# A change to a kernel

A Trainium2 kernel in Tile. Each change is traced through the code before it is run; then its result is given, and at the end why.

## The inputs

From the reference program:

~~~python
kernel_name = 'mk_seq_postln_d1_jaxref_r4_00c25b'
~~~

The reference program's inputs, by name, type and shape:

~~~text
L0_attn_hidden_states: float32 [8, 1024, 256]
L0_attn_Wq: float32 [256, 256]
L0_attn_bq: float32 [256]
L0_attn_Wk: float32 [256, 256]
L0_attn_bk: float32 [256]
L0_attn_Wv: float32 [256, 256]
L0_attn_bv: float32 [256]
L0_attn_Wo: float32 [256, 256]
L0_attn_bo: float32 [256]
L0_attn_gru_const: float32 [1, 16, 1, 1]
L0_attn_gru_W: float32 [8, 16]
L0_attn_gru_b: float32 [8]
L0_attn_rel_embed: float32 [80, 16]
L0_ffn_Wr: float32 [8, 256]
L0_ffn_W1: float32 [8, 256, 1024]
L0_ffn_b1: float32 [8, 1024]
L0_ffn_W2: float32 [8, 1024, 256]
L0_ffn_b2: float32 [8, 256]
L0_ffn_fw1: float32 [256, 1024]
L0_ffn_fb1: float32 [1024]
L0_ffn_fw2: float32 [1024, 256]
L0_ffn_fb2: float32 [256]
~~~

## The kernel

This version passes the check below. Parts that the changes do not touch are left out, as marked.

~~~python
import math
from contextlib import ExitStack
import numpy as np
import concourse.bass as bass
import concourse.tile as tile
from concourse import mybir
from concourse.masks import make_identity
from concourse._compat import with_exitstack
F32 = mybir.dt.float32
BF16 = mybir.dt.bfloat16
I32 = mybir.dt.int32
F32R = mybir.dt.float32r
# ... lines 13 to 15 left out
PSUM = bass.MemoryType.PSUM
DRAM = bass.MemoryType.DRAM
P = 128
H, D = 16, 16
NG, HG = 4, 4
E = H * D
# ... lines 22 to 24 left out
CH = 512
REACH = 192
NEAR = 2
EDGE = (NEAR + 1) * P - 1
STRIP = 2 * EDGE + 2
WIN = P + 2 * REACH
HALF = P // 2
# ... lines 32 to 35 left out
HP = 2
# ... lines 37 to 43 left out
FULL, GRAN = 3, 256
# ... lines 45 to 83 left out
):
    nc = tc.nc
    B, N, _ = x.shape
    T = B * N
    NI = N // P
    NCH = N // CH
    IPC = CH // P
    NK = E // P
    NF = FF // P
    CAP = capacity(T)
    assert CAP % P == 0 and N % CH == 0
# ... lines 95 to 97 left out
    keep = ctx.enter_context(tc.tile_pool(name="keep", bufs=1))
    dram = ctx.enter_context(tc.tile_pool(name="dram", bufs=1, space=DRAM))
    xd = dram.tile([ROWS, E + META], F32, name="xd")
    yd = dram.tile([FB0 + 1, E], F32, name="yd")
    ident = keep.tile([P, P], F32, name="ident")
    make_identity(nc, ident)
# ... lines 104 to 107 left out
    def layernorm(ypool, ys, outs, tag):
# ... lines 109 to 115 left out
        nc.vector.tensor_scalar(rstd, mv[:, :, 1], EPS, None, ALU.add)
        rs = ypool.tile([P, n], F32, tag=f"rs{tag}", name="rs")
        nc.gpsimd.tensor_tensor(rs, rstd, neghalf[:, :n], ALU.pow)
        for t, (y, o) in enumerate(zip(ys, outs)):
            nc.vector.tensor_scalar(
                o, y, mv[:, t, 0:1], rs[:, t : t + 1], ALU.subtract, ALU.mult
            )
    with ExitStack() as at:
        cst = at.enter_context(tc.tile_pool(name="cst", bufs=1))
        perb = at.enter_context(tc.tile_pool(name="perb", bufs=2))
        once = at.enter_context(tc.tile_pool(name="once", bufs=1))
        work = at.enter_context(tc.tile_pool(name="work", bufs=2))
        rt = at.enter_context(tc.tile_pool(name="rt", bufs=1))
        ps_s = at.enter_context(tc.tile_pool(name="ps_s", bufs=2, space=PSUM))
        ps_m = at.enter_context(tc.tile_pool(name="ps_m", bufs=1, space=PSUM))
        ps_x = at.enter_context(tc.tile_pool(name="ps_x", bufs=1, space=PSUM))
        ps_o = at.enter_context(tc.tile_pool(name="ps_o", bufs=1, space=PSUM))
# ... lines 133 to 148 stand in the diff
                    "(t p) e -> p t e", p=P
                ),
# ... lines 151 to 156 stand in the diff
        nc.sync.dma_start(
            out=gb_ld.rearrange("p g o -> p (g o)"), in_=gru_b.to_broadcast([P, 8])
        )
        gw_ld = cst.tile([P, 2, 4], F32, name="gw_ld")
        nc.sync.dma_start(out=gw_ld.rearrange("p g o -> p (g o)"), in_=gru_w)
        gc_sb = cst.tile([P, H], F32, name="gc_sb")
        nc.sync.dma_start(out=gc_sb, in_=gru_c.to_broadcast([P, H]))
        wq_sb = cst.tile([P, NK, E], F32, name="wq_sb")
        wk_sb = cst.tile([P, NK, E], F32, name="wk_sb")
        bq_sb = cst.tile([P, NK], F32, name="bq_sb")
        bk_sb = cst.tile([P, NK], F32, name="bk_sb")
        for sb, src in ((wk_sb, wk), (wq_sb, wq)):
            for k in range(NK):
                nc.scalar.dma_start(
                    out=sb[:, k, :].rearrange("p (h d) -> p h d", d=D),
                    in_=src[k * P : (k + 1) * P, :].rearrange("p (h w) -> p h w", w=32)[
                        :, :, :D
                    ],
                )
        for h in range(H):
            k, r = divmod(h * D, P)
            nc.scalar.dma_start(
                out=bk_sb[r : r + D, k : k + 1],
                in_=kcl[8:9, h * 32 : h * 32 + D].rearrange("o d -> d o"),
            )
            nc.scalar.dma_start(
                out=bq_sb[r : r + D, k : k + 1],
                in_=bq[(h % HG) * 32 : (h % HG) * 32 + D, h // HG : h // HG + 1],
            )
        wv_sb = cst.tile([P, NK, E], F32, name="wv_sb")
        wr_sb = cst.tile([P, NK, NE], F32, name="wr_sb")
        wo_sb = cst.tile([P, NK, E], F32, name="wo_sb")
        bo_sb = cst.tile([P, E], F32, name="bo_sb")
        bv_sb = cst.tile([P, E], F32, name="bv_sb")
        def later_weights():
            for sb, src in ((wv_sb, wv), (wr_sb, wr)):
                nc.sync.dma_start(out=sb, in_=src.rearrange("(k p) m -> p k m", p=P))
            nc.sync.dma_start(out=bv_sb, in_=bv.to_broadcast([P, E]))
            nc.sync.dma_start(out=bo_sb, in_=wo[D : D + 1, :].to_broadcast([P, E]))
            for h in range(H):
                k, r = divmod(h * D, P)
                nc.sync.dma_start(
                    out=wo_sb[r : r + D, k, :], in_=wo[h * 32 : h * 32 + D, :]
                )
        scale = 1.0 / math.sqrt(D)
        nc.vector.tensor_scalar(wq_sb, wq_sb, scale, None, ALU.mult)
        nc.vector.tensor_scalar(bq_sb, bq_sb, scale, None, ALU.mult)
        gs = cst.tile([P, 2], F32, name="gs")
        nc.vector.tensor_reduce(gs, gw_ld, AX.X, ALU.add)
        gb = cst.tile([P, 2], F32, name="gb")
        nc.vector.tensor_reduce(gb, gb_ld, AX.X, ALU.add)
        wg = cst.tile([P, NK, H, 2], F32, name="wg")
        nc.vector.tensor_copy(
            wg.rearrange("p k h g -> p (k h) g"),
            gs.unsqueeze(1).to_broadcast([P, NK * H, 2]),
        )
        for base, sign in ((0, 1), (D - 1, -1)):
            nc.gpsimd.affine_select(
                out=wg, in_=wg, compare_op=ALU.is_ge, fill=0.0, base=base,
                pattern=[[sign * P, NK], [-sign * D, H], [0, 2]], channel_multiplier=sign,
            )
        anti = cst.tile([P, P], F32, name="anti")
        nc.gpsimd.memset(anti, 0.0)
        nc.gpsimd.affine_select(
            out=anti, in_=anti, compare_op=ALU.not_equal, fill=1.0, base=-(P - 1),
# ... lines 222 to 253 left out
        strip = work.tile([H, STRIP], F32, tag="bias", name="strip")
        buckets = bucket_of(np.arange(STRIP) - EDGE)
        cuts = [0, *(np.flatnonzero(np.diff(buckets)) + 1), STRIP]
        for lo, hi in zip(cuts[:-1], cuts[1:]):
# ... lines 258 to 262 left out
        back = work.tile([H, STRIP], F32, tag="bias", name="back")
        for lo, hi in zip(cuts[:-1], cuts[1:]):
# ... lines 265 to 289 left out
        farb = cst.tile([P, 2, H], F32, name="farb")
        for side, bk in enumerate((int(farn[0]), int(far[0]))):
# ... lines 292 to 296 left out
        gd = [dram.tile([H, N], F32, name=f"gd{i}") for i in range(2)]
        qd = [dram.tile([3, E, N], BF16, name=f"qd{i}") for i in range(2)]
        kd = [dram.tile([3, E, N], BF16, name=f"kd{i}") for i in range(2)]
        dd = [dram.tile([3, E, N // 2], BF16, name=f"dd{i}") for i in range(2)]
        fd = [dram.tile([3, NI, H, N], BF16, name=f"fd{i}") for i in range(2)]
# ... lines 302 to 311 left out
        QS = [cst.tile([R_ALL, HP, N], BF16, name=f"qs{i}") for i in range(3)]
        KS = [cst.tile([R_ALL, HP, N], BF16, name=f"ks{i}") for i in range(3)]
        KD = [cst.tile([R_SHIFT, HP, N // 2], BF16, name=f"ks_d{i}") for i in range(2)]
# ... lines 315 to 333 left out
        def clearing():
            for rows in (xd[:, :], yd[1:, :]):
                per, width = rows.shape[0] // P, rows.shape[1]
                spread = rows.rearrange("(p n) e -> p n e", p=P)
                for lo in range(0, per, 4):
                    n = min(4, per - lo)
                    nc.sync.dma_start(
                        out=spread[:, lo : lo + n, :],
                        in_=zero[:, :, :width].to_broadcast([P, n, width]),
                    )
                    for _ in range(4):
                        yield
            nc.sync.dma_start(out=yd[0:1, :], in_=zero[0:1, 0, :E])
        def first_part(n, parts, rest):
            after(n, lambda: nc.scalar.copy(parts[:, 0, :], rest))
            after(n + 1, lambda: nc.gpsimd.tensor_tensor(
                rest, rest, parts[:, 0, :], ALU.subtract
            ))
        def second_part(n, parts, rest):
            after(n, lambda: nc.scalar.copy(parts[:, 1, :], rest))
            after(n + 1, lambda: nc.gpsimd.tensor_tensor(
                parts[:, 2, :], rest, parts[:, 1, :], ALU.subtract
            ))
        class Batch:
            pass
        def first_parts(parts, rest):
            nc.scalar.copy(parts[:, 0, :], rest)
            nc.gpsimd.tensor_tensor(rest, rest, parts[:, 0, :], ALU.subtract)
        def last_parts(parts, rest):
            nc.scalar.copy(parts[:, 1, :], rest)
            nc.gpsimd.tensor_tensor(parts[:, 2, :], rest, parts[:, 1, :], ALU.subtract)
        BANK, HELD, SLOW, FREE, ODD = range(5)
        waiting = []
        def after(n, what):
            waiting.append([n, what])
# ... lines 369 to 372 left out
                waiting.remove(w)
                w[1]()
        def prologue(b, pieces):
            me = batches[b]
            xT = once.tile([P, NK, N], F32, tag="xT", name=f"xT{b}")
            for n in range(NI // 2):
                yield BANK
                pt = bank("pt")
                ptv = pt.rearrange("p (k t n) -> p k t n", k=NK, t=2)
                for k in range(NK):
                    for t in range(2):
                        nc.tensor.transpose(
                            ptv[:, k, t, :], pieces[n][:, t, k * P : (k + 1) * P], ident
                        )
                yield HELD
                nc.scalar.copy(
# ... lines 389 to 539 stand in the diff
            for j in range(0, NI, 2):
                yield BANK
                pv = bank("pv")
                pvv = pv.rearrange("p (j e) -> p j e", j=2)
                for jj in range(2):
                    for k in range(NK):
                        nc.tensor.matmul(
                            pvv[:, jj, :],
                            xT[:, k, (j + jj) * P : (j + jj + 1) * P],
                            wv_sb[:, k, :],
                            start=(k == 0),
                            stop=(k == NK - 1),
                        )
                yield SLOW
                for jj in range(2):
                    nc.vector.tensor_tensor(
                        v[:, j + jj, :, 0:D],
                        pvv[:, jj, :].rearrange("p (h d) -> p h d", h=H),
# ... lines 558 to 564 stand in the diff
                xt[:, t : t + 2, :E], xt[:, t : t + 2, :E],
                bo_sb.unsqueeze(1).to_broadcast([P, 2, E]), ALU.add,
            )
        def epilogue(b, me):
            xt, oD = me.xt, me.oD
            for t in range(0, NI, 2):
                yield BANK
                po = bank("po")
                pov = po.rearrange("p (t e) -> p t e", t=2)
                for tt in range(2):
                    for k in range(NK):
                        nc.tensor.matmul(
                            pov[:, tt, :],
                            oD[:, k, (t + tt) * P : (t + tt + 1) * P],
                            wo_sb[:, k, :],
                            start=(k == 0),
                            stop=(k == NK - 1),
                        )
                yield SLOW
                nc.vector.tensor_tensor(
                    xt[:, t : t + 2, :E], xt[:, t : t + 2, :E], pov, ALU.add
                )
            mv = rt.tile([P, NI, 2], F32, tag="mva", name="mva")
            for t in range(NI):
                if t % 2 == 0:
                    yield FREE
                st = rt.tile([P, 6], F32, tag="sta", name="sta", bufs=2)
                nc.vector.bn_stats(st, xt[:, t, :E])
                nc.vector.bn_aggr(mv[:, t, :], st)
            yield FREE
            rs = rt.tile([P, NI], F32, tag="rsa", name="rsa")
            nc.gpsimd.tensor_tensor(rs, mv[:, :, 1], eps_c, ALU.add)
            nc.gpsimd.tensor_tensor(rs, rs, neghalf, ALU.pow)
            off = rt.tile([P, NI], F32, tag="offa", name="offa")
            nc.gpsimd.tensor_tensor(off, mv[:, :, 0], rs, ALU.mult)
            nc.gpsimd.tensor_tensor(off, zero[:, 0, :NI], off, ALU.subtract)
            yield FREE
            for t in range(NI):
                if t % 2 == 0:
                    yield FREE
                nc.scalar.activation(
                    xt[:, t, :E], xt[:, t, :E], AF.Identity,
                    bias=off[:, t : t + 1], scale=rs[:, t : t + 1],
                )
            lg = rt.tile([P, NI, NE], F32, tag="lg", name="lg")
            for t in range(0, NI, 2):
                yield BANK
                px = bank("px")
                pxv = px.rearrange("p (t k n) -> p t k n", t=2, k=NK)
                for tt in range(2):
                    for k in range(NK):
                        nc.tensor.transpose(
                            pxv[:, tt, k, :], xt[:, t + tt, k * P : (k + 1) * P], ident
                        )
                yield HELD
                x1T = rt.tile([P, 2, NK, P], F32, tag="x1T", name="x1T")
                nc.scalar.copy(x1T.rearrange("p t k n -> p (t k n)"), px)
                yield BANK
                pl = bank("pl")[:, : 2 * NE].rearrange("p (t e) -> p t e", t=2)
                for tt in range(2):
                    for k in range(NK):
                        nc.tensor.matmul(
                            pl[:, tt, :], x1T[:, tt, k, :], wr_sb[:, k, :],
                            start=(k == 0), stop=(k == NK - 1),
                        )
                yield HELD
                nc.scalar.copy(lg[:, t : t + 2, :], pl)
            def small(tag, *shape):
                return rt.tile([P, *shape], F32, tag=tag, name=f"{tag}{b}")
            def over_e(a):
                return a.unsqueeze(2).to_broadcast([P, NI, NE])
            mult, add, sub = (
# ... lines 637 to 703 left out
            for e in range(NE):
                yield FREE
                if e:
                    sub(stay, stay, spill)
                mult(who, match[:, e, :], stay)
                running(e)
                yield BANK
                pc = count(e)
                yield SLOW
                nc.vector.tensor_scalar(
                    place[:, :, e], pc, float(e * CAP - 1), None, ALU.add
                )
                nc.vector.scalar_tensor_tensor(
                    spill, pc, float(CAP), who, ALU.is_gt, ALU.mult
# ... lines 718 to 720 left out
            yield FREE
# ... lines 722 to 725 left out
            yield BANK
            pc = count(NE)
            yield SLOW
            nc.vector.tensor_scalar(fbrow, pc, float(FB0 - 1), None, ALU.add)
            if b == B - 1:
                yield BANK
                pf = bank("pf")[:, : NE + 1]
                nc.tensor.matmul(pf, ones, now[:, :, NI - 1], start=True, stop=True)
                yield SLOW
                nc.vector.tensor_copy(counts, pf)
            ts = slice(b * NI, (b + 1) * NI)
            ss = [small(f"s{k}", NI) for k in range(TOP_K)]
            yield FREE
            for k in range(TOP_K):
                mult(oh[k], oh[k], place)
                mult(top[k], top[k], both)
                mult(xt[:, :, M_W + k], top[k], stay)
            add(xt[:, :, M_W], xt[:, :, M_W], fell)
            yield FREE
            for k in range(TOP_K):
                nc.vector.tensor_reduce(ss[k], oh[k], AX.X, ALU.add)
            yield FREE
            for k, s in enumerate(ss):
                diff = small(f"diff{k}", NI)
                sub(diff, fbrow, s)
                mult(diff, diff, fell)
                add(s, s, diff)
                nc.gpsimd.tensor_copy(slot_i[k][:, ts], s)
                add(xt[:, :, M_PL + k], s, ones[:, :NI])
            nc.gpsimd.tensor_scalar(
                xt[:, :, M_TOK], number, 1.0, float(b * N), ALU.mult, ALU.add
            )
            streams.start(scatters(b, xt))
        def scatters(b, xt):
            for t in range(NI):
                col = b * NI + t
                for k in range(TOP_K):
                    yield ODD
                    nc.gpsimd.indirect_dma_start(
                        out=xd[:, :],
                        out_offset=bass.IndirectOffsetOnAxis(
                            ap=slot_i[k][:, col : col + 1], axis=0
                        ),
                        in_=xt[:, t, :],
                        in_offset=None,
                    )
        batches = [Batch() for _ in range(B)]
# ... lines 773 to 779 stand in the diff
                    out=QS[u % 3][R_FAR:R_SHIFT],
                    in_=fd[b % 2][:, :, hp * HP : (hp + 1) * HP, :].rearrange(
                        "a j h n -> (a j) h n"
                    ),
                )
            src, dst = ((kd, KS[u % 3]), (dd, KD[u % 2]), (qd, QS[u % 3]))[which]
            for r, parts in enumerate(PRODUCTS):
                nc.sync.dma_start(
                    out=dst[r * D : (r + 1) * D],
                    in_=src[b % 2][parts[which != 2], heads, :].rearrange(
                        "(h d) n -> d h n", d=D
                    ),
                )
        def load_max_bias(u):
            hp = u % UB
            biasb = work.tile([P, HP * 2 * MWIN + HALF], BF16, tag="biasb", name=f"biasb{u}")
            view = biasb[:, : HP * 2 * MWIN].rearrange("p (h a u) -> p h a u", h=HP, a=2)
            sd = stripb[:, :, :]
            for a in range(2):
                nc.sync.dma_start(
                    out=view[:, :, a, :],
                    in_=bass.AP(
                        sd.tensor, sd.offset + (a * H + hp * HP) * STRIP,
# ... lines 803 to 806 left out
        def clear_max_bias(u):
# ... lines 808 to 810 left out
            nc.gpsimd.memset(view[:HALF, :, :, :HALF], 0.0)
            nc.gpsimd.memset(view[HALF:, :, :, MWIN - HALF :], 0.0)
        def load_bias(u):
            hp = u % UB
            bias = work.tile([P, HP, WIN], F32, tag="bias", name=f"bias{u}")
            nc.sync.dma_start(
                out=bias,
                in_=blocks[hp * HP : (hp + 1) * HP, :, :].rearrange("h p u -> p h u"),
            )
            units[u].bias, units[u].gates, units[u].gb = bias, {}, {}
        SPLIT = 3
        def load_gates(u, which):
            b, hp = divmod(u, UB)
            lo, hi = (near(0)[0], near(SPLIT - 1)[1]) if which == 0 else (
                near(SPLIT)[0], near(NI - 1)[1]
            )
            gates = rt.tile([P, HP, hi - lo], F32, tag=f"gates{which}", name=f"gates{u}")
            gr = gd[b % 2][:, :]
            nc.sync.dma_start(
                out=gates,
                in_=bass.AP(
                    gr.tensor, gr.offset + hp * HP * N + lo, [[0, P], [N, HP], [1, hi - lo]]
                ),
            )
            units[u].gates[which] = lo, gates
        def near(j):
            return max(j * P - REACH, 0), min((j + 1) * P + REACH, N)
        def gate_biases(u, j):
            me = units[u]
            lo, hi = near(j)
            off = lo - (j * P - REACH)
            at, gates = me.gates[int(j >= SPLIT)]
            gb_ = work.tile([P, HP, WIN], F32, tag="gb", name=f"gb{u}_{j}", bufs=4)
            nc.gpsimd.tensor_tensor(
                gb_[:, :, off : off + hi - lo],
                me.bias[:, :, off : off + hi - lo],
                gates[:, :, lo - at : hi - at],
                ALU.mult,
            )
            me.gb[j] = gb_
        def diagonal(u, i):
            b, hp = divmod(u, UB)
# ... lines 853 to 863 left out
        def half_scores(m, a, pm):
# ... lines 865 to 867 left out
            lo, hi = max(i - NEAR, 0), min(i + NEAR + 1, NI)
# ... lines 869 to 898 left out
            pm = ps_m.tile([P, CH], F32, tag="pm1", name="pm1")
# ... lines 900 to 905 left out
        def max_fold(m):
# ... lines 907 to 909 left out
            nc.vector.tensor_tensor_reduce(
# ... lines 911 to 913 left out
                scale=1.0,
# ... lines 915 to 919 left out
        def shift(u):
# ... lines 921 to 926 left out
            rows = rt.tile([HP * NI, 2, P], BF16, tag="row", name=f"row{u}", bufs=2)
# ... lines 928 to 933 left out
            def store():
                for a in range(2):
                    nc.sync.dma_start(
                        out=QS[u % 3][R_SHIFT + a : R_SHIFT + a + 1].rearrange(
                            "o h (i q) -> o (h i) q", q=P
                        ),
                        in_=rows[:, a, :],
                    )
# ... lines 942 to 954 left out
        def exps(u, j, c):
            me = units[u]
            sc = me.sc
            lo, hi = near(j)
            lo, hi = max(lo, c * CH), min(hi, (c + 1) * CH)
# ... lines 960 to 967 left out
            pr = work.tile([P, HP, CH], F32, tag="pr", name=f"pr{u}_{j}", bufs=5)
            nc.scalar.activation(pr, sc, AF.Exp)
            me.pr = (me.pr if c else []) + [pr]
        def products(u, j, prs):
            b, hp = divmod(u, UB)
# ... lines 973 to 982 left out
        def take_outputs(u):
# ... lines 984 to 1002 left out
            after(1, move_sums)
            after(3, lambda: nc.vector.reciprocal(me.sums, me.sums))
            after(4, move_back)
        def divide(u):
            b, hp = divmod(u, UB)
            me = units[u]
            pb = bank("pb")
# ... lines 1010 to 1012 left out
            yield SLOW
            nc.vector.tensor_tensor(me.osb, me.osb, pb, ALU.mult)
            def store():
                if hp == 0:
                    batches[b].oD = once.tile([P, NK, N], F32, tag="oD", name=f"oD{b}")
                oD = batches[b].oD
                k, r0 = divmod(hp * HP * D, P)
                for c in range(NCH):
                    for h in range(HP):
                        r = (c * HP + h) * 32
                        nc.sync.dma_start(
                            out=oD[r0 + h * D : r0 + (h + 1) * D, k, c * CH : (c + 1) * CH],
                            in_=me.osb[r : r + D, :],
                        )
            after(1, store)
        OVER = 5
        class Streams:
# ... lines 1030 to 1035 left out
            def start(self, *gens):
                started = ([g, next(g, OVER)] for g in gens)
                self.of = self.of + [st for st in started if st[1] != OVER]
            def go(self, st):
                st[1] = next(st[0], OVER)
                self.moved.append(st)
                self.holder = st if st[1] in (HELD, SLOW) else None
# ... lines 1043 to 1048 left out
            def free(self, odd=True):
                tick()
                for st in list(self.of):
                    if (st[1] == FREE or odd and st[1] == ODD) and st not in self.moved:
# ... lines 1053 to 1055 left out
                self.of = [st for st in self.of if st[1] != OVER]
            def bank(self, others=True):
                if self.holder:
                    return
                if self.own:
                    self.go([self.own.pop(0), BANK])
                    return
                for st in self.of:
                    if others and st[1] == BANK and st not in self.moved:
                        self.go(st)
                        self.of.sort(key=lambda x: x is st)
                        break
            def step(self):
                self.held()
                self.free()
                self.bank()
            def drain(self):
# ... lines 1073 to 1081 stand in the diff
            for which in range(3):
                load_unit(u, which)
            load_max_bias(u)
            clear_max_bias(u)
        load_bias(0)
        for which in range(2):
            load_gates(0, which)
        for m in range(LEAD):
            if m:
                max_fold(m - 1)
            if m == STEPS:
                streams.drain()
                streams.own.append(shift(0))
            streams.held()
            max_first(m)
            streams.free()
            streams.bank()
            max_second(m)
        streams.drain()
        for j in range(2):
            gate_biases(0, j)
        G = UNITS * STEPS
        def rows(b):
            yield FREE
            load_x(b)
            for _ in range(3):
                yield FREE
            for t in range(0, NI, 2):
                if t % 4 == 0:
                    yield FREE
# ... lines 1112 to 1118 stand in the diff
                yield FREE
                yield from prologue(b + 1, pieces)
        for g in range(G + 12):
            u, s = divmod(g, STEPS)
            j, c = divmod(s, NCH)
            b, sb = divmod(g, UB * STEPS)
            m = g + LEAD
            if g < G:
                if sb == 12:
                    assert not streams.of or streams.of[0][0].__name__ == "scatters"
                    if b:
                        streams.start(epilogue(b - 1, batches[b - 1]))
                    streams.start(begin(b))
                if sb == 60:
                    streams.start(rows(b))
                if u + 2 < UNITS:
# ... lines 1135 to 1149 left out
            streams.held()
# ... lines 1151 to 1155 left out
            streams.free(c == 1)
            if c == 1 and 1 < g < G + NCH:
                pu, pj = (u, j - 1) if j else (u - 1, NI - 1)
                products(pu, pj, prs)
            if c == 1 and g < G:
                prs = units[u].pr
            if u and s == DIVIDE_AT:
                streams.own.append(divide(u - 1))
            if s == SHIFT_AT and u + 1 < UNITS:
                streams.own.append(shift(u + 1))
            behind = c == 0 and streams.read == SLOW
            others = s + 1 != SHIFT_AT
            if not behind:
                streams.bank(others)
            if m < G and g < G:
                max_second(m, c == 0 and not behind and not streams.holder)
            if behind:
                streams.bank(others)
            if g < G and c == 0:
                gu, gj = divmod(g // 2 + 2, NI)
                if gu < UNITS:
                    gate_biases(gu, gj)
# ... lines 1178 to 1183 stand in the diff
        wpool = ex.enter_context(tc.tile_pool(name="wpool", bufs=2))
        tok = ex.enter_context(tc.tile_pool(name="tok", bufs=4))
        hid = ex.enter_context(tc.tile_pool(name="hid", bufs=2))
        sm = ex.enter_context(tc.tile_pool(name="sm", bufs=3))
        ps_t = ex.enter_context(tc.tile_pool(name="ps_t", bufs=2, space=PSUM))
        ps_h = ex.enter_context(tc.tile_pool(name="ps_h", bufs=4, space=PSUM))
        ps_y = ex.enter_context(tc.tile_pool(name="ps_y", bufs=2, space=PSUM))
        b1_sb = wpool.tile([P, NE + 1, NF], F32, name="b1_sb", bufs=1)
        nc.sync.dma_start(out=b1_sb, in_=b1)
        place1 = wpool.tile([P, IPC], F32, name="place1", bufs=1)
        nc.gpsimd.iota(
            place1, pattern=[[P, IPC]], base=1, channel_multiplier=1,
            allow_small_or_imprecise_dtypes=True,
        )
        of = out.rearrange("b n e -> (b n) e")
        def load_rows(row, size, tag="xs", bufs=3):
            xs = tok.tile(
                [P, size // P, E + META], F32, tag=tag, name=f"xs{row}", bufs=bufs
# ... lines 1202 to 1207 left out
        def chunk(e, row, size, xs, w1_sb, w2_sb, b2_sb):
            n = size // P
            xsT = hid.tile([P, NK, CH], F32, tag="xsT", name=f"xsT{row}")
            for k in range(NK):
                pt = ps_t.tile([P, CH], F32, tag="pt", name=f"pt{row}_{k}")
                for t in range(n):
                    nc.tensor.transpose(
                        pt[:, t * P : (t + 1) * P], xs[:, t, k * P : (k + 1) * P], ident
                    )
                nc.scalar.copy(xsT[:, k, :size], pt[:, :size])
            def small(tag, dt=F32):
                return sm.tile([P, IPC], dt, tag=tag, name=f"{tag}{row}")[:, :n]
            ends = []
            for k in range(TOP_K):
                end = small(f"end{k}")
                nc.vector.scalar_tensor_tensor(
                    end, xs[:, :n, M_PL + k], float(row), place1[:, :n],
                    ALU.subtract, ALU.is_equal,
                )
                if e < NE:
                    nc.vector.scalar_tensor_tensor(
                        end, xs[:, :n, M_PL + 1 - k], float(e * CAP), end,
                        ALU.is_le, ALU.mult,
                    )
                ends.append(end)
            end = ends[0]
            if e < NE:
                end = small("end")
                nc.vector.tensor_tensor(end, ends[0], ends[1], ALU.add)
            dst = small("dst")
            nc.vector.scalar_tensor_tensor(
                dst, end, -float(FAR_AWAY), xs[:, :n, M_TOK], ALU.mult, ALU.add
            )
            nc.vector.tensor_scalar(dst, dst, float(FAR_AWAY), None, ALU.add)
            dst_i = small("dst_i", I32)
            nc.vector.tensor_copy(dst_i, dst)
            if e < NE:
                def pick(tag, a, b_):
                    t0, t1 = small(tag), small(tag + "t")
                    nc.vector.tensor_tensor(t0, ends[0], a, ALU.mult)
                    nc.vector.tensor_tensor(t1, ends[1], b_, ALU.mult)
                    nc.vector.tensor_tensor(t0, t0, t1, ALU.add)
# ... lines 1250 to 1268 left out
            for f in range(NF):
# ... lines 1270 to 1278 left out
                nc.scalar.activation(
                    hT[:, f, :size], ph[:, :size], AF.Gelu, bias=b1_sb[:, e, f : f + 1],
                    scale=1.0,
# ... lines 1282 to 1284 left out
                py = ps_y.tile([P, E], F32, tag="py", name=f"py{row}_{t}")
# ... lines 1286 to 1332 left out
        rest = CAP - FULL * CH
# ... lines 1334 to 1402 left out
def kernel(**inputs):
# ... lines 1404 to 1408 left out
    args = [
        nc.dram_tensor(name, a.shape, mybir.dt.from_np(a.dtype), kind="ExternalInput").ap()
# ... lines 1411 to 1413 left out
    args.append(nc.dram_tensor("out_0_dram", shape, F32, kind="ExternalOutput").ap())
# ... lines 1415 to 1418 left out
~~~

## The check

Each version is built for the chip and then run in the instruction-level simulator with its race detector on. The run must end, and the outputs must be finite and agree with the reference within bounds. A version can fail by a data race, a semaphore race, a deadlock, NaN or inf, wrong values, a read of memory that it has not written, or a refusal by the build. The simulator fills memory that was never written with NaN and refuses most reads of bytes that still belong to an earlier tile. Tile gives a tile its slot at its first write; tiles of one tag take their slots in the order in which the code first writes them, while other ready work may be reordered; a deadlock over slots is found when the kernel is built.

## Change 1, to the kernel above

~~~diff
--- before.py
+++ after.py
@@ -133,16 +133,19 @@
         UB = H // HP
         STEPS = NI * NCH
         UNITS = B * UB
+        banks = [(ps_x, "bank")]
         def bank(name):
-            return ps_x.tile([P, CH], F32, tag="bank", name=name)
+            pool, tag = banks[0]
+            banks.append(banks.pop(0))
+            return pool.tile([P, CH], F32, tag=tag, name=name)
         def load_x(b):
             xt = perb.tile([P, NI, E + META], F32, tag="xt", name=f"xt{b}")
             nc.sync.dma_start(
                 out=xt[:, :, :E], in_=x[b].rearrange("(t p) e -> p t e", p=P)
             )
             batches[b].xt = xt
-        def load_piece(b, n):
-            xp = work.tile([P, 2, E], F32, tag="xp", name=f"xp{b}_{n}", bufs=3)
+        def load_piece(b, n, tag="xp", bufs=3):
+            xp = work.tile([P, 2, E], F32, tag=tag, name=f"xp{b}_{n}", bufs=bufs)
             nc.sync.dma_start(
                 out=xp,
                 in_=x[b, n * 2 * P : (n + 1) * 2 * P, :].rearrange(
@@ -151,6 +154,7 @@
             )
             return xp
         first_pieces = [load_piece(0, n) for n in range(3)]
+        first_pieces.append(load_piece(0, 3, "rest", 2))
         emb = work.tile([NBUCKET, H], F32, tag="osb", name="emb", bufs=1)
         nc.sync.dma_start(out=emb, in_=rel)
         gb_ld = cst.tile([P, 2, 4], F32, name="gb_ld")
@@ -389,151 +393,10 @@
                     xT[:, :, n * 2 * P : (n + 1) * 2 * P],
                     pt.rearrange("p (k n) -> p k n", k=NK),
                 )
-                if n + 3 < NI // 2:
+                if len(pieces) < NI // 2:
                     pieces.append(load_piece(b, len(pieces)))
-            z = work.tile([P, NI, H, 2], F32, tag="z", name="z", bufs=1)
-            for t in range(0, NI, 4):
-                yield BANK
-                pg = bank("pg")[:, : 8 * H].rearrange("p (t m) -> p t m", t=4)
-                for tt in range(4):
-                    for k in range(NK):
-                        nc.tensor.matmul(
-                            pg[:, tt, :],
-                            xT[:, k, (t + tt) * P : (t + tt + 1) * P],
-                            wg[:, k].rearrange("p h g -> p (h g)"),
-                            start=(k == 0),
-                            stop=(k == NK - 1),
-                        )
-                yield SLOW
-                nc.vector.tensor_tensor(
-                    z[:, t : t + 4].rearrange("p t h g -> p (t h) g"),
-                    pg.rearrange("p t (h g) -> p (t h) g", g=2),
-                    gb.unsqueeze(1).to_broadcast([P, 4 * H, 2]),
-                    ALU.add,
-                )
-            yield FREE
-            z = z.rearrange("p t h g -> p (t h) g")
-            nc.scalar.activation(z, z, AF.Tanh, scale=0.5)
-            yield FREE
-            nc.gpsimd.tensor_scalar(z, z, 0.5, 0.5, ALU.mult, ALU.add)
-            g3 = rt.tile([P, NI, 3, H], F32, tag="g", name="g")
-            g = g3[:, :, 0, :]
-            za, zb = (z[:, :, i].rearrange("p (t h) -> p t h", t=NI) for i in range(2))
-            nc.gpsimd.tensor_tensor(
-                g, zb, gc_sb.unsqueeze(1).to_broadcast([P, NI, H]), ALU.mult
-            )
-            nc.gpsimd.tensor_scalar(g, g, 1.0, -1.0, ALU.mult, ALU.add)
-            nc.gpsimd.tensor_tensor(g, g, za, ALU.mult)
-            nc.gpsimd.tensor_scalar(g, g, 1.0, 2.0, ALU.mult, ALU.add)
-            for side in range(2):
-                nc.gpsimd.tensor_tensor(
-                    g3[:, :, 1 + side, :], g,
-                    farb[:, side, :].unsqueeze(1).to_broadcast([P, NI, H]), ALU.mult,
-                )
-            yield FREE
-            yield BANK
-            pr = bank("pr")
-            nc.tensor.matmul(
-                pr[:, : NI * H].rearrange("p (t h) -> p t h", t=NI), anti, g,
-                start=True, stop=True,
-            )
-            yield HELD
-            me.grev = rt.tile([P, NI, H], F32, tag="grev", name="grev", bufs=2)
-            nc.scalar.copy(me.grev.rearrange("p t h -> p (t h)"), pr[:, : NI * H])
-            for c in range(NCH):
-                yield BANK
-                pt = bank("pgt")[: 3 * H, :]
-                for i in range(IPC):
-                    nc.tensor.transpose(
-                        pt[:, i * P : (i + 1) * P],
-                        g3[:, c * IPC + i].rearrange("p s h -> p (s h)"),
-                        ident,
-                    )
-                yield HELD
-                gT = rt.tile([H, CH], F32, tag="gT", name="gT", bufs=2)
-                nc.scalar.copy(gT, pt[:H, :])
-                parts = work.tile([3 * H, 3, CH], BF16, tag="parts", name="parts", bufs=3)
-                nc.scalar.copy(parts[:, 0, :], pt)
-                yield SLOW
-                rest = work.tile([3 * H, CH], F32, tag="rest", name="rest")
-                nc.vector.tensor_tensor(rest, pt, parts[:, 0, :], ALU.subtract)
-                def store(c=c, gT=gT, parts=parts):
-                    nc.sync.dma_start(
-                        out=gd[b % 2][:, c * CH : (c + 1) * CH], in_=gT
-                    )
-                    for side in range(2):
-                        for j in range(NI):
-                            lo, hi = ((j + 1) * P + REACH, N) if side == 0 else (
-                                0, j * P - REACH
-                            )
-                            lo, hi = max(lo, c * CH), min(hi, (c + 1) * CH)
-                            if lo < hi:
-                                nc.sync.dma_start(
-                                    out=fd[b % 2][:, j, :, lo:hi].rearrange(
-                                        "a h n -> h a n"
-                                    ),
-                                    in_=parts[
-                                        (1 + side) * H : (2 + side) * H, :,
-                                        lo - c * CH : hi - c * CH,
-                                    ],
-                                )
-                second_part(1, parts, rest)
-                after(3, store)
-            def halves(m):
-                ms = slice(m * P, (m + 1) * P)
-                for c in range(NCH):
-                    for w_sb, b_sb, dst in ((wk_sb, bk_sb, kd), (wq_sb, bq_sb, qd)):
-                        yield BANK
-                        cs = slice(c * CH, (c + 1) * CH)
-                        bias = b_sb[:, m : m + 1]
-                        pq = bank("pq")
-                        for k in range(NK):
-                            nc.tensor.matmul(
-                                pq, w_sb[:, k, ms], xT[:, k, cs],
-                                start=(k == 0), stop=(k == NK - 1),
-                            )
-                        yield HELD
-                        parts = work.tile([P, 3, CH], BF16, tag="parts", name="parts", bufs=3)
-                        nc.scalar.activation(
-                            parts[:, 0, :], pq, AF.Identity, bias=bias, scale=1.0
-                        )
-                        pv = pq.rearrange("p (j a n) -> p j a n", a=2, n=HALF)
-                        if dst is kd:
-                            second = rt.tile([P, CH // 2], F32, tag="second", name="second")
-                            sv = second.rearrange("p (j n) -> p j n", n=HALF)
-                            nc.scalar.activation(
-                                sv, pv[:, :, 1, :], AF.Identity, bias=bias, scale=1.0
-                            )
-                        yield SLOW
-                        rest = work.tile([P, CH], F32, tag="rest", name="rest")
-                        nc.vector.scalar_tensor_tensor(
-                            rest, pq, bias, parts[:, 0, :], ALU.add, ALU.subtract
-                        )
-                        second_part(1, parts, rest)
-                        after(3, lambda t=parts, dst=dst, cs=cs: nc.sync.dma_start(
-                            out=dst[b % 2][:, ms, cs].rearrange("a r n -> r a n"), in_=t
-                        ))
-                        if dst is kd:
-                            dif = rt.tile([P, CH // 2], F32, tag="dif", name="dif")
-                            dparts = work.tile(
-                                [P, 3, CH // 2], BF16, tag="dparts", name="dparts"
-                            )
-                            nc.vector.scalar_tensor_tensor(
-                                dif.rearrange("p (j n) -> p j n", n=HALF),
-                                pv[:, :, 0, :], bias, sv, ALU.add, ALU.subtract,
-                            )
-                            first_part(1, dparts, dif)
-                            second_part(3, dparts, dif)
-                            after(5, lambda t=dparts, c=c: nc.sync.dma_start(
-                                out=dd[b % 2][
-                                    :, ms, c * (CH // 2) : (c + 1) * (CH // 2)
-                                ].rearrange("a r n -> r a n"),
-                                in_=t,
-                            ))
-                def done():
-                    me.rows = (m + 1) * P
-                after(6, done)
-            yield from halves(0)
+            streams.start(gating(b, xT))
+            yield from halves(b, xT, 0)
             v = perb.tile([P, NI, H, D + 1], F32, tag="v", name=f"v{b}")
             me.v = v
             nc.gpsimd.memset(v[:, :, :, D : D + 1], 1.0)
@@ -558,7 +421,153 @@
                         bv_sb.rearrange("p (h d) -> p h d", h=H),
                         ALU.add,
                     )
-            yield from halves(1)
+            yield from halves(b, xT, 1)
+        def gating(b, xT):
+            me = batches[b]
+            z = work.tile([P, NI, H, 2], F32, tag="z", name="z", bufs=1)
+            for t in range(0, NI, 4):
+                yield BANK
+                pg = bank("pg")[:, : 8 * H].rearrange("p (t m) -> p t m", t=4)
+                for tt in range(4):
+                    for k in range(NK):
+                        nc.tensor.matmul(
+                            pg[:, tt, :],
+                            xT[:, k, (t + tt) * P : (t + tt + 1) * P],
+                            wg[:, k].rearrange("p h g -> p (h g)"),
+                            start=(k == 0),
+                            stop=(k == NK - 1),
+                        )
+                yield SLOW
+                nc.vector.tensor_tensor(
+                    z[:, t : t + 4].rearrange("p t h g -> p (t h) g"),
+                    pg.rearrange("p t (h g) -> p (t h) g", g=2),
+                    gb.unsqueeze(1).to_broadcast([P, 4 * H, 2]),
+                    ALU.add,
+                )
+            yield FREE
+            z = z.rearrange("p t h g -> p (t h) g")
+            nc.scalar.activation(z, z, AF.Tanh, scale=0.5)
+            yield FREE
+            nc.gpsimd.tensor_scalar(z, z, 0.5, 0.5, ALU.mult, ALU.add)
+            g3 = rt.tile([P, NI, 3, H], F32, tag="g", name="g")
+            g = g3[:, :, 0, :]
+            za, zb = (z[:, :, i].rearrange("p (t h) -> p t h", t=NI) for i in range(2))
+            nc.gpsimd.tensor_tensor(
+                g, zb, gc_sb.unsqueeze(1).to_broadcast([P, NI, H]), ALU.mult
+            )
+            nc.gpsimd.tensor_scalar(g, g, 1.0, -1.0, ALU.mult, ALU.add)
+            nc.gpsimd.tensor_tensor(g, g, za, ALU.mult)
+            nc.gpsimd.tensor_scalar(g, g, 1.0, 2.0, ALU.mult, ALU.add)
+            for side in range(2):
+                nc.gpsimd.tensor_tensor(
+                    g3[:, :, 1 + side, :], g,
+                    farb[:, side, :].unsqueeze(1).to_broadcast([P, NI, H]), ALU.mult,
+                )
+            yield FREE
+            yield BANK
+            pr = bank("pr")
+            nc.tensor.matmul(
+                pr[:, : NI * H].rearrange("p (t h) -> p t h", t=NI), anti, g,
+                start=True, stop=True,
+            )
+            yield HELD
+            me.grev = rt.tile([P, NI, H], F32, tag="grev", name="grev", bufs=2)
+            nc.scalar.copy(me.grev.rearrange("p t h -> p (t h)"), pr[:, : NI * H])
+            for c in range(NCH):
+                yield BANK
+                pt = bank("pgt")[: 3 * H, :]
+                for i in range(IPC):
+                    nc.tensor.transpose(
+                        pt[:, i * P : (i + 1) * P],
+                        g3[:, c * IPC + i].rearrange("p s h -> p (s h)"),
+                        ident,
+                    )
+                yield HELD
+                gT = rt.tile([H, CH], F32, tag="gT", name="gT", bufs=2)
+                nc.scalar.copy(gT, pt[:H, :])
+                parts = work.tile([3 * H, 3, CH], BF16, tag="parts", name="parts", bufs=3)
+                nc.scalar.copy(parts[:, 0, :], pt)
+                yield SLOW
+                rest = work.tile([3 * H, CH], F32, tag="rest", name="rest")
+                nc.vector.tensor_tensor(rest, pt, parts[:, 0, :], ALU.subtract)
+                def store(c=c, gT=gT, parts=parts):
+                    nc.sync.dma_start(
+                        out=gd[b % 2][:, c * CH : (c + 1) * CH], in_=gT
+                    )
+                    for side in range(2):
+                        for j in range(NI):
+                            lo, hi = ((j + 1) * P + REACH, N) if side == 0 else (
+                                0, j * P - REACH
+                            )
+                            lo, hi = max(lo, c * CH), min(hi, (c + 1) * CH)
+                            if lo < hi:
+                                nc.sync.dma_start(
+                                    out=fd[b % 2][:, j, :, lo:hi].rearrange(
+                                        "a h n -> h a n"
+                                    ),
+                                    in_=parts[
+                                        (1 + side) * H : (2 + side) * H, :,
+                                        lo - c * CH : hi - c * CH,
+                                    ],
+                                )
+                second_part(1, parts, rest)
+                after(3, store)
+                me.gated = c + 1 == NCH
+        def halves(b, xT, m):
+            me = batches[b]
+            ms = slice(m * P, (m + 1) * P)
+            for c in range(NCH):
+                for w_sb, b_sb, dst in ((wk_sb, bk_sb, kd), (wq_sb, bq_sb, qd)):
+                    yield BANK
+                    cs = slice(c * CH, (c + 1) * CH)
+                    bias = b_sb[:, m : m + 1]
+                    pq = bank("pq")
+                    for k in range(NK):
+                        nc.tensor.matmul(
+                            pq, w_sb[:, k, ms], xT[:, k, cs],
+                            start=(k == 0), stop=(k == NK - 1),
+                        )
+                    yield HELD
+                    parts = work.tile([P, 3, CH], BF16, tag="parts", name="parts", bufs=3)
+                    nc.scalar.activation(
+                        parts[:, 0, :], pq, AF.Identity, bias=bias, scale=1.0
+                    )
+                    pv = pq.rearrange("p (j a n) -> p j a n", a=2, n=HALF)
+                    if dst is kd:
+                        second = rt.tile([P, CH // 2], F32, tag="second", name="second")
+                        sv = second.rearrange("p (j n) -> p j n", n=HALF)
+                        nc.scalar.activation(
+                            sv, pv[:, :, 1, :], AF.Identity, bias=bias, scale=1.0
+                        )
+                    yield SLOW
+                    rest = work.tile([P, CH], F32, tag="rest", name="rest")
+                    nc.vector.scalar_tensor_tensor(
+                        rest, pq, bias, parts[:, 0, :], ALU.add, ALU.subtract
+                    )
+                    second_part(1, parts, rest)
+                    after(3, lambda t=parts, dst=dst, cs=cs: nc.sync.dma_start(
+                        out=dst[b % 2][:, ms, cs].rearrange("a r n -> r a n"), in_=t
+                    ))
+                    if dst is kd:
+                        dif = rt.tile([P, CH // 2], F32, tag="dif", name="dif")
+                        dparts = work.tile(
+                            [P, 3, CH // 2], BF16, tag="dparts", name="dparts"
+                        )
+                        nc.vector.scalar_tensor_tensor(
+                            dif.rearrange("p (j n) -> p j n", n=HALF),
+                            pv[:, :, 0, :], bias, sv, ALU.add, ALU.subtract,
+                        )
+                        first_part(1, dparts, dif)
+                        second_part(3, dparts, dif)
+                        after(5, lambda t=dparts, c=c: nc.sync.dma_start(
+                            out=dd[b % 2][
+                                :, ms, c * (CH // 2) : (c + 1) * (CH // 2)
+                            ].rearrange("a r n -> r a n"),
+                            in_=t,
+                        ))
+            def done():
+                me.rows = (m + 1) * P
+            after(6, done)
         def add_bias(b, t):
             xt = batches[b].xt
             nc.gpsimd.tensor_tensor(
@@ -773,7 +782,7 @@
         units = [Batch() for _ in range(UNITS)]
         def load_unit(u, which):
             b, hp = divmod(u, UB)
-            assert batches[b].rows >= (hp + 1) * HP * D
+            assert batches[b].gated and batches[b].rows >= (hp + 1) * HP * D
             heads = slice(hp * HP * D, (hp + 1) * HP * D)
             if which == 2:
                 nc.sync.dma_start(
@@ -1073,9 +1082,9 @@
                 while self.of or self.own or self.holder or waiting:
                     self.step()
         streams = Streams()
+        batches[0].rows, batches[0].gated = 0, False
         streams.start(prologue(0, first_pieces))
-        batches[0].rows = 0
-        while batches[0].rows < P:
+        while batches[0].rows < P or not batches[0].gated:
             streams.step()
         clear = clearing()
         for u in range(2):
@@ -1112,7 +1121,7 @@
                 add_bias(b, t)
         def begin(b):
             if b + 1 < B:
-                batches[b + 1].rows = 0
+                batches[b + 1].rows, batches[b + 1].gated = 0, False
                 yield FREE
                 pieces = [load_piece(b + 1, n) for n in range(3)]
                 yield FREE
@@ -1178,6 +1187,7 @@
             if u and s == 1:
                 take_outputs(u - 1)
             next(clear, None)
+        banks += [(ps_m, "pm0"), (ps_m, "pm1")]
         streams.start(epilogue(B - 1, batches[B - 1]))
         streams.drain()
     with ExitStack() as ex:
~~~

### Trace

**Step 1. Hunks in order.**
- `bank` now rotates over the list `banks`, at first only `(ps_x, "bank")`. `load_piece` gains `tag` and `bufs`.
- A fourth first piece is loaded under `work` tag "rest" with 2 slots.
- The prologue loads another piece only if `len(pieces) < NI // 2`. Its gate code moves out to a generator `gating`, started as its own stream. `halves` takes `b, xT`.
- `gating` holds z, g3, grev, gT, parts and rest, and the stores to `gd` and `fd`. It sets `me.gated` at the end of each c trip.
- `load_unit` asserts `gated`. The start loop waits for `rows >= P` and `gated`. `begin` resets both.
- After the main loop, `banks` gains `(ps_m, "pm0")` and `(ps_m, "pm1")`.

**Step 2. Fourth piece under "rest".** The piece is `[P, 2, E]` F32, 2*256*4 = 2048 B. `rest` is `[P, CH]` F32, 512*4 = 2048 B. The slot size does not grow. Could a later `rest` overwrite it before its transposes? `rest` tiles are first written after the n = 3 transposes in code order, and the tile's release depends on all its accessors, the transposes included. With `range(NI // 2)` covering four pieces (N = 1024, NI = 8, NCH = 2, as the four explicit pieces imply), batch 0 has 4 and loads none, while batch 1 has 3 and loads piece 3 at n = 0. The piece indices are right.

**Step 3. Starting a stream from inside a stream.** `start` builds `self.of + [...]`. It is reached inside `go`, after the prologue's last HELD. `gating` runs up to its first `yield BANK` and is appended. `free` iterates over `list(self.of)` and `bank` breaks after its sort, so the reassigned list loses nothing. The new generator is not the one already running, so no re-entry occurs.

**Step 4. Slots shared by the two streams.** A bank round takes the bank at t, writes parts at t+1 and rest at t+2, and its store is queued about two ticks later. Alternating rounds are at least two steps apart, so the fourth parts write falls near t+7, after the first store at about t+4. For rest with 2 slots, the third is written at about t+6 and the first is last read by t+4. `dif` and `dparts` belong to `halves` alone, which now runs no faster than before. No slot cycle appears.

**Step 5. What does `gated` promise?** The gating loop ends with
`second_part(1, parts, rest)`, `after(3, store)`, `me.gated = c + 1 == NCH`.
`after` only appends to `waiting`. The store is traced three ticks later, so `gated` is True before the DMA to `gd` and `fd` for c = 1 exists. `rows`, by contrast, is set inside a deferred `done` under `after(6, done)`. In the old order gating finished before `halves(0)` began, so `done` always came well after the gate stores. The new order removes that guarantee. Whether it bites depends on which flag comes last.

**Step 6. Run the streams.** The bodies of `held` and `tick` are partly left out. The printed `step` is held, free (tick), bank, and streams in `moved` are skipped. Let P be the prologue and G gating.
- S0: P copies and starts G; the bank goes to G (pg 0).
- S1: G adds; bank to P (kd, c0). S2: P becomes SLOW. S3: P reaches BANK; bank to G (pg 1).
- S4: G reaches FREE; bank to P (qd, c0). S5: tanh. S6: the g arithmetic. S7: G reaches BANK; bank to P (kd, c1).
- S9: bank to G (pr). S10: bank to P (qd, c1).
- S12: P finishes `halves(0)` and queues `done` with 6; bank to G (pgt, c0).
- S14: G queues the c0 store, `gated` False; bank to P (pv).
- S15: bank to G (pgt, c1). S17: G queues the c1 store with 3 and sets `gated` True.

`done` fires after the sixth tick, S12 to S17. The c1 store fires after the third tick, S17 to S19. If `tick` counts one later, both shift by one. The start loop therefore ends at S17 or S18, with the c1 store still in `waiting`.

**Step 7. Could the unseen details rescue it?** That would need `done` to come two or more steps later relative to gating's end. G needs 5 bank rounds plus FREE yields and P needs 4, and `self.of.sort(key=lambda x: x is st)` makes them alternate, so G ends last. The suspicion stays open and leads to the readers.

**Step 8. The readers.** Right after the loop come `load_unit(u, which)` for two units, `load_bias(0)` and `load_gates(0, which)`. None of the printed lines among them ticks `waiting`; the first `streams.free()` is inside the later `for m in range(LEAD)`. `load_gates(0, 0)` reads `gd[0]` columns 0 to near(2)[1] = 384 + 192 = 576. `load_gates(0, 1)` reads from 3*128 - 192 = 192 to 1024. Only columns 0 to 511 have a traced write (c0, queued S14, fired about S16). Columns 512 to 1023 of `gd[0]` have none. Tile orders by trace history, so the later store becomes a write after the read and the read gets never-written DRAM. `load_unit(u, 2)` likewise reads `fd[0]` without its c1 part. Whether hidden lines zero `fd` is not shown. `gd` is a plain `dram.tile([H, N], F32)`, and its only printed writer is `store`.

**Step 9. Other batches.** For batch 1 the loads come long after sb = 12, so the queued store has had its ticks. `grev` is copied before `gated`, so it is not exposed.

**Step 10. Extra banks.** `pm1` is `[P, CH]` F32 in `ps_m`. The line that creates `pm0` is left out, but `half_scores(m, a, pm)` suggests it exists. By then the score work is over, and tile releases order the reuse. Groups in one bank run one after another, each finished before the next `start`. The PSUM page of the Trainium skill says a starting matmul clears bits and not data, so earlier results survive.

**Step 11. Weighing.** The early `gated` flag is met first, in the start-up of batch 0, and follows from trace order on every schedule. Tile orders both accesses, so it is not a race. It should surface as a read of `gd` columns never written, with NaN in the gates as its consequence.

Verdict before the run: it reads memory that it has not written, or goes out of bounds (chance of passing: 9 in 100).

### Result

The version produced NaN or inf.

~~~text
NonfiniteError: gd0_368 has 16384 nan elements, 11.11111111111111%
~~~

## Trying a fix

Steps 5, 6 and 8 found this fault. The percentage implies 147456 elements, which is `gates0` at 128*2*576; 16384 is 128*2*64, the columns 512 to 575 of `gd0` that the undelivered c = 1 `store` should fill. `gated` must follow that store.

~~~diff
--- before.py
+++ after.py
@@ -511,7 +511,7 @@
                                     ],
                                 )
+                    me.gated = c + 1 == NCH
                 second_part(1, parts, rest)
                 after(3, store)
-                me.gated = c + 1 == NCH
         def halves(b, xT, m):
             me = batches[b]
~~~

The flag becomes the last statement of `store`, so the start loop keeps stepping until the DMAs to `gd` and `fd` for c = 1 are traced, and both the gate and the far-row loads follow them. The streams stay separate. Start-up runs a few steps longer, and the assert for batch 1 sees the flag a few ticks later, with likely ample margin. A second fault hidden by the NaN is the main risk. Chance of passing: 85 in 100.

The patched version passed the check.

The run confirms that the c = 1 `store` was missing; it did not test the new banks or any other hunk alone, and the patched version was not run on a chip. Setting `gated` as the last statement of `store` cures the fault. The two streams and every hunk of the change stay; only the flag, and with it the end of the start loop, moves behind that store. `rows` was already deferred, so the printed code shows no second flag to mend.

## Why change 1 failed

The code decides this: `after` only appends to `waiting`, so a flag set beside a queued store promises nothing about that store. Before the change, program order protected these lines: gating ended before `halves(0)` began, and `done` was queued later still.

A chip would be harmed too (not run). By the code the load precedes the store, so it would fetch whatever the DRAM held, and nothing would make those gates right.

The trace in hindsight. The cause was reached. The run reports as NaN what the verdict filed as a never-written read, with NaN as its consequence. Steps 5, 6 and 8 decided it.

Step 7 is false in "makes them alternate": step 6's own run gives the prologue both S4 and S7, while gating yields FREE. Gating still ends last.

Step 4's "near t+7" fits only the closest spacing. In step 6's run, parts are written at S8, S11, S13 and S16, so with t = 7 the fourth falls at t+9, still after the store.

Steps 6 and 7 leaned on the left-out `held` and `tick`, and step 10 on the left-out `pm0` line. The 64 missing columns settle that the c = 0 store was in and the c = 1 store was not. Whether hidden lines zero `fd` stays open from step 8; the patched version puts that read behind the store as well.

To carry over. When work moves into a separately scheduled generator and a flag replaces program order, check that the flag is set no earlier than the deferred stores it vouches for are issued, above all for the last chunk and where the consumer follows with no tick between.
